# A change to a kernel

A Trainium2 kernel in raw Bass. Each change is traced through the code before it is run; then its result is given, and at the end why.

## The inputs

From the reference program:

~~~python
kernel_name = 'mk_flamingo_gated_d1_seqx_r8_b656b7'
~~~

The reference program's inputs, by name, type and shape:

~~~text
x: float32 [32, 100, 256]
ctx_2048: float32 [32, 1444, 256]
g_xattn: float32 [1]
g_ffn: float32 [1]
L0_xattn_Wq: float32 [256, 256]
L0_xattn_bq: float32 [256]
L0_xattn_Wk: float32 [256, 256]
L0_xattn_bk: float32 [256]
L0_xattn_Wv: float32 [256, 256]
L0_xattn_bv: float32 [256]
L0_xattn_Wo: float32 [256, 256]
L0_xattn_bo: float32 [256]
L0_ffn_Wr: float32 [256, 12]
L0_ffn_br: float32 [12]
L0_ffn_w1: float32 [12, 256, 640]
L0_ffn_b1: float32 [12, 640]
L0_ffn_w2: float32 [12, 640, 256]
L0_ffn_b2: float32 [12, 256]
L0_ffn_Wp1: float32 [256, 128]
L0_ffn_bp1: float32 [128]
L0_ffn_Wp2: float32 [128, 1]
L0_ffn_bp2: float32 [1]
~~~

## The kernel

This version passes the check below. Parts that the changes do not touch are left out, as marked.

~~~python
import concourse.bass as bass
from concourse import mybir
from contextlib import ExitStack
F32 = mybir.dt.float32
F32R = mybir.dt.float32r
I32 = mybir.dt.int32
U32 = mybir.dt.uint32
ALU = mybir.AluOpType
ACT = mybir.ActivationFunctionType
AX = mybir.AxisListType
B, SQ, D, T = 32, 100, 256, 1444
NH, HD = 16, 16
KD = D // 128
NT = (T + 127) // 128
TW = [min(128, T - 128 * i) for i in range(NT)]
TPC = 4
NC = NT // TPC
CW = [sum(TW[TPC * j:TPC * j + TPC]) for j in range(NC)]
NP = NH // 2
UH = 4
MAXES = NC * NH
VW = HD + 1
SCALE = 1.0 / float(HD) ** 0.5
EPS = 1e-5
NE, TOPK, FF = 12, 3, 640
FM = FF // 128
RT = 128
RESULTS = 2
WX = KD * FF + FM
WW = WX + FM * D
ROOM = (4 * NE * WW + 31) // 32 * 32
TILES = (B * SQ * TOPK + NE * (RT - 1)) // RT
REGION = B * SQ + RT
XW = D + NE + 1
SLOTS = B * SQ
NCMP = (B * SQ + RT - 1) // RT
AT_XQ, AT_MAX, AT_NEG, AT_SCORE, AT_PV, AT_POST = -5, 6, 18, 20, 21, 33
FIRST, LAST = AT_XQ - 5, NT * (B - 1) + AT_POST + 13
PROBS = 10
WIDE = NT * (B - 1) + 13
SINGLE = NT * (B - 2) + 6
SMALL = {AT_XQ: "xq", AT_XQ + 1: "qt", AT_NEG: "nm", AT_POST: "ut", AT_POST + 1: "at", AT_POST + 2: "o",
         AT_POST + 4: "xt", AT_POST + 5: "lg", AT_POST + 9: "px"}
CONST_SLOT = 3
def batch_at(g, offset):
    return (g - offset) // NT if (g - offset) % NT == 0 and 0 <= g - offset < NT * B else None
def tile_at(g, offset):
    return divmod(g - offset, NT) if 0 <= g - offset < NT * B else (None, None)
def small_jobs(g):
    jobs = [(kind, batch_at(g, at)) for at, kind in SMALL.items() if batch_at(g, at) is not None]
    jobs.sort(key=lambda job: job[0] != "nm")
    return jobs + [("const", 0)] * (g == CONST_SLOT)
def visit_of(tile):
    return tile // 2 if tile < SINGLE else SINGLE // 2 + tile - SINGLE
SMALL_NO = {job: n for n, job in enumerate(job for g in range(FIRST, LAST) for job in small_jobs(g))}
def wait(eng, sem, value):
    if not isinstance(value, int) or value > 0:
        eng.wait_ge(sem, value)
def program(nc, x, ctxT, g_xattn, g_ffn, wqT, bq, wkT, bk, wvT, bv, woT, bo, wr, br,
            w1, b1, w2, b2, wp1, bp1, wp2, bp2, out):
    xs = nc.dram_tensor("rows_by_expert", [NE * REGION, XW], F32, kind="Internal").ap()
    ys = nc.dram_tensor("results_by_token", [1 + (2 * RESULTS - 1) * SLOTS + TILES * RT, D], F32, kind="Internal").ap()
    x1s = nc.dram_tensor("after_attention", [B, SQ, D], F32, kind="Internal").ap()
    qd = nc.dram_tensor("queries", [2, 32, 2 * KD, 4, SQ], F32, kind="Internal").ap()
    with ExitStack() as ctx:
        table = ctx.enter_context(nc.sbuf_tensor("table", [128, 3 * TILES + NE], I32))
        wexp = ctx.enter_context(nc.sbuf_tensor("wexp", [128, NE + 1], F32))
        first = (nc.sbuf_base + 31) // 32 * 32
        w_all = nc.alloc_sbuf_tensor_at("w_all", [128, NE, WW], F32, offset=first)
        b2_w = nc.alloc_sbuf_tensor_at("b2_w", [128, NE + 1, D], F32, offset=first + ROOM)
        attention(nc, x, ctxT, g_xattn, wqT, bq, wkT, bk, wvT, bv, woT, bo, wr, br,
                  xs, ys, x1s, qd, table, wexp, w_all, b2_w, w1, b1, w2, b2)
        experts(nc, xs, ys, x1s, table, wexp, w_all, b2_w, g_ffn, wp1, bp1, wp2, bp2, out)
def attention(nc, x, ctxT, g_xattn, wqT, bq, wkT, bk, wvT, bv, woT, bo, wr, br,
              xs, ys, x1s, qd, table, wexp, w_all, b2_w, w1, b1, w2, b2):
    with ExitStack() as ctx:
        def sb(name, shape, dt=F32):
            return ctx.enter_context(nc.sbuf_tensor(name, shape, dt))
        def pb(name, shape):
            return ctx.enter_context(nc.psum_tensor(name, shape, F32))
        def sem(name):
            return ctx.enter_context(nc.semaphore(name))
# ... lines 83 to 87 left out
        q_stack = {p: sb(f"q_stack{p}", [97, NP, 2 * SQ], F32R) for p in (2, 0)}
        v_ones = [sb("v_ones0", [128, NT, NH, VW])]
        k_stack = [sb(f"k_stack{p}", [97, NP, T], F32R) for p in range(2)]
        w_qo = sb("w_qo", [128, 2, KD, D])
# ... lines 92 to 103 left out
        kth = sb("kth", [SQ, TOPK, NE])
        base = sb("base", [SQ, NE])
        slots_i = sb("slots_i", [SQ, TOPK, NE], I32)
        slots = sb("slots", [SQ, TOPK, NE])
# ... lines 108 to 113 left out
        tail = ctx_raw[:].rearrange("p k c -> p (k c)")
        zero_rows, ones_wide = tail[:, 0:XW], tail[0:SQ, 272:400]
        tile_no_i, tile_no = tail[:, 400:400 + TILES].bitcast(I32), tail[:, 500:500 + TILES]
        full_i, full = tail[:, 600:600 + NCMP].bitcast(I32), tail[:, 640:640 + NCMP]
# ... lines 118 to 141 left out
        x1 = sb("x1", [SQ, D])
# ... lines 143 to 202 left out
        q_stacked = sem("q_stacked")
        max_done = sem("max_done")
        max_read = sem("max_read")
        neg_max_ready = sem("neg_max_ready")
        max_row_in = sem("max_row_in")
        score_done = sem("score_done")
        exp_done = sem("exp_done")
        pv_done = sem("pv_done")
        pv_read = sem("pv_read")
        res_loaded = sem("res_loaded")
# ... lines 213 to 231 left out
        cleared = sem("cleared")
        res_cleared = sem("res_cleared")
        pool_own = sem("pool_own")
        experts_in = sem("experts_in")
        N_WEIGHTS, N_CONST, ROW = 9, 8 + NE + TOPK, 76
        k0 = [128 * TPC * j for j in range(NC)]
        def stack_keys(eng, b, j, o, some):
            for q in some:
                dst = k_stack[b % 2][:, 4 * o + q, k0[j]:k0[j] + CW[j]].bitcast(F32)
                src = k_hl[32 * q:32 * q + 32, o, :, 0:CW[j]].bitcast(F32)
                eng.dma_start(dst[0:64, :], src).then_inc(k_stacked[j][o], 16)
                eng.dma_start(dst[64:96, :], src[:, 1, :]).then_inc(k_stacked[j][o], 16)
        N_TAIL = 4
        results = [ys[1 + SLOTS * k:1 + SLOTS * (k + 1), :].rearrange("(p i) d -> p i d", p=128)
                   for k in range(RESULTS)]
        def clear_pads(eng, some):
            eng.wait_ge(pad_ready, 1)
            for e in some:
                row = eng.value_load(table[0:1, 3 * TILES + e:3 * TILES + e + 1], min_val=0,
                                     max_val=NE * REGION - RT)
                eng.dma_start(xs[bass.ds(row, RT), :].rearrange("(r p) d -> p r d", p=128),
                              zero_rows.unsqueeze(1).broadcast_to([128, RT // 128, XW])).then_inc(cleared, 16)
        drain_banks = [score_ps[0], score_ps[1], v_ps, k_ps]
        def banks_of(n):
            return 2 if n < UH * (WIDE - AT_SCORE) + 4 else 4
        def score_bank(n):
            return score_ps[n % 2] if n < UH * (WIDE - AT_SCORE) else drain_banks[n % 4]
        block = ctx.enter_context(nc.Block())
        @block.sync
        def _(sp):
            def load_ctx(c):
                b, j = divmod(c, NC)
                wait(sp, ctx_split, c)
                sp.dma_start(ctx_raw[:, :, 0:CW[j]], ctxT[b][:, :, k0[j]:k0[j] + CW[j]]).then_inc(ctx_in, 16)
            def load_experts(some):
                for e in some:
                    sp.dma_start(w_all[:, e, 0:KD * FF].rearrange("p (k f) -> p k f", k=KD), w1[e]).then_inc(experts_in, 16)
                    sp.dma_start(w_all[:, e, KD * FF:WX], b1[e]).then_inc(experts_in, 16)
                    sp.dma_start(w_all[:, e, WX:WW].rearrange("p (m d) -> p m d", m=FM), w2[e]).then_inc(experts_in, 16)
# ... lines 271 to 283 left out
            for g in range(FIRST, LAST):
# ... lines 285 to 289 left out
                for j in range(NC):
                    for o in range(KD):
# ... lines 292 to 294 left out
                        wait(sp, k_read, KD * (NC * b + j) + o + 1)
                        wait(sp, score_done, UH * (NT * (b - 2) + TPC * (j + 1)))
                        stack_keys(sp, b, j, o, (0, 1) if g < AT_SCORE else (0, 1, 2, 3))
                b = batch_at(g, AT_XQ + 3)
# ... lines 299 to 305 left out
                if b is not None:
                    wait(sp, q_written, 16 * 4 * (b + 1))
                    wait(sp, score_done, NT * UH * (b - 2))
                    if b < 3:
                        sp.wait_ge(stack_ready, b + 1)
# ... lines 311 to 330 left out
                if b is not None:
                    wait(sp, small_read, SMALL_NO["o", b] + 1)
                    sp.dma_start(x1s[b], x1[:]).then_inc(x1_stored, 16)
                if g == NT * B:
                    sp.wait_ge(v_done, NT * B)
                    sp.wait_ge(k_done, KD * NC * B)
                    for j in range(NC):
                        for o in range(KD):
                            sp.wait_ge(k_stacked[j][o], 16 * 8 * B)
                    load_experts(range(0, 3))
                if g == NT * (B - 1) + AT_PV + 1:
                    sp.wait_ge(score_done, UH * NT * (B - 1))
                    sp.wait_ge(max_done, NH * NC * (B - 1))
                    sp.wait_ge(pv_done, visit_of(NT * (B - 1) - 1) + 1)
                    load_experts(range(3, 10))
                if g == NT * B + AT_PV - 1:
                    sp.wait_ge(score_done, UH * NT * B)
                    sp.wait_ge(max_done, NH * NC * B)
                    load_experts(range(10, NE))
                    sp.dma_start(b2_w[:, 0:NE, :], b2.partition_broadcast(128)).then_inc(experts_in, 16)
            clear_pads(sp, range(0, NE, 2))
            sp.wait_ge(x1_stored, 16 * B)
            sp.wait_ge(cleared, 16 * NE)
            sp.wait_ge(res_cleared, 16 * RESULTS)
            sp.wait_ge(experts_in, 16 * (3 * NE + 1))
        @block.gpsimd
        def _(pool):
            pool.memset(zero[:], 0.0).then_inc(const_ready, 1)
            pool.memset(ident[:], 0.0).then_inc(pool_setup, 1)
            pool.wait_ge(pool_setup, 1)
            pool.affine_select(out=ident[:], in_=ident[:], compare_op=ALU.not_equal, fill=1.0, base=0,
                               pattern=[[-1, 128]], channel_multiplier=1).then_inc(const_ready, 1)
            pool.memset(half[:], -0.5).then_inc(const_ready, 1)
            pool.memset(eps[:], EPS).then_inc(const_ready, 1)
            pool.wait_ge(const_ready, 4)
            def constants():
# ... lines 367 to 369 left out
                pool.wait_ge(pool_setup, 3)
                pool.affine_select(out=tri[:], in_=tri[:], compare_op=ALU.is_gt, fill=0.0, base=0,
                                   pattern=[[1, SQ]], channel_multiplier=-1).then_inc(const_ready, 1)
                pool.affine_select(out=lower[:], in_=lower[:], compare_op=ALU.is_gt, fill=0.0, base=0,
                                   pattern=[[1, NE], [-1, NE]], channel_multiplier=0).then_inc(const_ready, 1)
                for e in range(NE):
                    pool.memset(base[:, e:e + 1], float(e * REGION)).then_inc(const_ready, 1)
                for k in range(TOPK):
                    pool.memset(kth[:, k, :], float(k)).then_inc(const_ready, 1)
                pool.iota(slots_i[:], pattern=[[0, TOPK], [0, NE]], base=1,
                          channel_multiplier=1).then_inc(const_ready, 1)
                pool.memset(counts[:], 0.0).then_inc(counted, 1)
                pool.wait_ge(counted, 1)
            def split(c):
# ... lines 384 to 387 left out
                for k, cols in parts:
                    ins = pool.tensor_tensor(ctx_hi[:, c % 2, k, cols], ctx_raw[:, k, cols],
                                             zero[:].broadcast_to([128, CW[j] // 2]), ALU.add)
                ins.then_inc(ctx_hi_ready, 1)
                wait(pool, ctx_hi_ready, c + 1)
# ... lines 393 to 397 left out
            def inv_std(mv, rstd, ready):
                pool.tensor_tensor(rstd[:, 1:2], mv[:, 1:2], eps[:], ALU.add).then_inc(pool_own, 1)
                n_own[0] += 1
                pool.wait_ge(pool_own, n_own[0])
                pool.tensor_tensor(rstd[:, 0:1], rstd[:, 1:2], half[:], ALU.pow).then_inc(ready, 1)
            for g in range(FIRST, LAST):
# ... lines 404 to 409 left out
                if g == NT * B - 6:
                    pool.wait_ge(ctx_split, NC * B)
                    pool.memset(zero_rows, 0.0).then_inc(tail_consts, 1)
                    pool.memset(ones_wide, 1.0).then_inc(tail_consts, 1)
                    pool.iota(tile_no_i, pattern=[[1, TILES]], base=0, channel_multiplier=0).then_inc(tail_consts, 1)
                    pool.iota(full_i, pattern=[[RT, NCMP]], base=0, channel_multiplier=0).then_inc(tail_consts, 1)
                b = batch_at(g, AT_XQ - 2)
                if b is not None:
# ... lines 418 to 439 left out
        def _(act):
            act.wait_ge(weights_in, 16 * N_WEIGHTS)
            act.activation(gate[:], gate_raw[:], ACT.Tanh).then_inc(gate_ready, 1)
            def exps(g, u):
                b, i = tile_at(g, AT_SCORE)
                if b is None:
                    return
                n, tw = UH * (NT * b + i) + u, TW[i]
                wait(act, score_done, n + 1)
                if n >= PROBS:
                    act.wait_ge(pv_done, visit_of((n - PROBS) // UH) + 1)
                act.activation(probs[0:tw, n % PROBS, :], score_bank(n)[0:tw, 0:UH * SQ],
                               ACT.Exp, scale=SCALE).then_inc(exp_done, 1)
# ... lines 453 to 458 left out
            for g in range(FIRST, LAST):
                b = batch_at(g, AT_POST)
                if b is not None:
                    wait(act, pv_done, visit_of(NT * (b + 1) - 1) + 1)
                    act.activation(pv_out[:], pv_ps[:, 0:4 * SQ], ACT.Copy).then_inc(pv_read, 1)
                exps(g, 0)
# ... lines 465 to 480 left out
                if b is not None:
                    wait(act, small_done, SMALL_NO["nm", b] + 1)
                    wait(act, max_row_in, 16 * b)
                    act.activation(neg_max_rows[:], small_ps[0:NH, 0:SQ], ACT.Copy).then_inc(small_read, 1)
                exps(g, 1)
                b = batch_at(g, AT_XQ + 2)
# ... lines 487 to 504 left out
                if b is not None:
# ... lines 506 to 508 left out
                    if b >= 2:
                        act.wait_ge(pv_done, visit_of(NT * (b - 2) + i) + 1)
                    act.activation(v_ones[b % 2][0:TW[i], i, :, 0:HD],
                                   v_ps[0:TW[i], 0:D].rearrange("p (h d) -> p h d", h=NH),
                                   ACT.Copy).then_inc(v_read, 1)
                exps(g, 3)
# ... lines 515 to 521 left out
                if b is not None:
                    wait(act, logits_ready, b + 1)
                    act.activation(pexp[:], logits[:], ACT.Exp, bias=small[:, 0:1],
                                   accum_out=small[:, 1:2]).then_inc(pexp_ready, 1)
                b = batch_at(g, AT_POST + 9)
                if b is not None:
                    wait(act, topv_ready, b + 1)
                    act.activation(ew[:], topv[:], ACT.Exp, bias=small[:, 3:4],
                                   accum_out=small[:, 4:5]).then_inc(ew_ready, 1)
                if g in (NT * B, NT * B + 10):
                    act.wait_ge(tail_consts, N_TAIL)
                    act.dma_start(results[g > NT * B], zero_rows[:, 0:D].unsqueeze(1).broadcast_to(
                        [128, SLOTS // 128, D])).then_inc(res_cleared, 16)
            clear_pads(act, range(1, NE, 2))
        @block.vector
        def _(dve):
            own = [0]
            def link(ins):
                own[0] += 1
                ins.then_inc(setup, 1)
                dve.wait_ge(setup, own[0])
# ... lines 543 to 547 left out
            def set_stack(p):
                dve.memset(q_stack[p][:].bitcast(F32), 0.0).then_inc(stack_ready, 1)
            def set_ones(p):
                link(dve.memset(v_ones[p][:, :, :, HD:VW], 1.0))
                link(dve.memset(v_ones[p][:, NT - 1], 0.0))
                link(dve.memset(v_ones[p][0:TW[NT - 1], NT - 1, :, HD:VW], 1.0))
                dve.sem_inc(v_ones_set, 1)
            n_chain = [0]
            def maxes(g, c):
                b, s = tile_at(g, AT_MAX)
                if b is None:
                    return
                m, j, h = MAXES * b + UH * s + c, s // TPC, UH * (s % TPC) + c
                wait(dve, max_done, m + 1)
                dve.tensor_reduce(max_part[b % 2][:, h, j:j + 1], max_ps[m % 2][0:SQ, 0:CW[j]], AX.X,
                                  ALU.max).then_inc(max_read, 1)
            def then_chain(ins):
                n_chain[0] += 1
                ins.then_inc(dve_own, 1)
            def after_chain():
                dve.wait_ge(dve_own, n_chain[0])
            p_other = pr[:].unsqueeze(1).broadcast_to([SQ, NE, NE])
            p_self = pr[:].unsqueeze(2).broadcast_to([SQ, NE, NE])
            for g in range(FIRST, LAST):
                if g == AT_XQ + 1:
                    set_ones(0)
                    set_stack(0)
                if g == CONST_SLOT - 1:
                    dve.wait_ge(weights_in, 16 * N_WEIGHTS)
                    link(dve.tensor_copy(bv_wide[:, 0, :], bv_c[:, 0:1].broadcast_to([128, SQ])))
                    dve.tensor_copy(bv_wide[:, 1, :], bv_c[:, 1:2].broadcast_to([128, SQ])).then_inc(bias_ready, 1)
                if g == CONST_SLOT + 2:
                    set_stack(1)
# ... lines 581 to 624 left out
                if b is not None:
                    wait(dve, ew_ready, b + 1)
                    then_chain(dve.reciprocal(small[:, 5:6], small[:, 4:5]))
                    wait(dve, small_done, SMALL_NO["px", b] + 1)
                    dve.tensor_tensor(place[:], small_ps[0:SQ, 0:NE], base[:], ALU.add).then_inc(small_read, 1)
                b = batch_at(g, AT_POST + 11)
                if b is not None:
# ... lines 632 to 768 left out
            def step(ins):
                n_tail[0] += 1
                ins.then_inc(tail_own, 1)
                dve.wait_ge(tail_own, n_tail[0])
            def wide(ap, shape, axis):
                return ap.unsqueeze(axis).broadcast_to(shape)
            dve.wait_ge(tail_consts, N_TAIL)
            dve.wait_ge(pv_done, visit_of(NT * B - 1) + 1)
            step(dve.tensor_copy(tile_no, tile_no_i))
            step(dve.tensor_copy(full, full_i))
# ... lines 779 to 805 left out
        def _(pe):
            def scores(g, u):
# ... lines 808 to 819 left out
                for p in range(2):
                    ins = pe.matmul(score_bank(n)[0:TW[i], 2 * SQ * p:2 * SQ * (p + 1)],
                                    k_stack[b % 2][:, 2 * u + p, 128 * i:128 * i + TW[i]],
                                    q_stack[b % 3][:, 2 * u + p, :], start=True, stop=True)
                ins.then_inc(score_done, 1)
            def maxes(g, c):
                b, s = tile_at(g, AT_MAX)
# ... lines 827 to 835 left out
                pe.matmul(max_ps[m % 2][0:SQ, 0:CW[j]],
                          q_stack[b % 3][0:96, h // 2, SQ * (h % 2):SQ * (h % 2) + SQ],
                          k_stack[b % 2][0:96, h // 2, k0[j]:k0[j] + CW[j]],
                          start=True, stop=True).then_inc(max_done, 1)
            def values(g, k):
                b, i = tile_at(g, 0)
                if b is None:
                    return
                tw, keys = TW[i], slice(128 * (i % TPC), 128 * (i % TPC) + TW[i])
                if k == 0:
                    wait(pe, v_read, NT * b + i)
                for p, (w, c) in enumerate(((w_hi, ctx_hi), (w_lo, ctx_hi), (w_hi, ctx_lo))):
                    ins = pe.matmul(v_ps[0:tw, 0:D], c[:, (NC * b + i // TPC) % 2, k, keys], w[:, 1, k, :],
                                    start=(k == 0 and p == 0), stop=(k == KD - 1 and p == 2))
                if k == KD - 1:
                    ins.then_inc(v_done, 1)
# ... lines 852 to 867 left out
            def times_v(g):
# ... lines 869 to 871 left out
                first = last - 1 if NT * b + last < SINGLE else last
                wait(pe, exp_done, UH * (NT * b + last + 1))
                if first == 0:
                    wait(pe, v_read, NT * (b + 1))
# ... lines 876 to 878 left out
                for i in range(first, last + 1):
                    for u in range(4):
                        n = UH * (NT * b + i) + u
                        for h in range(UH):
                            ins = pe.matmul(pv_ps[32 * h:32 * h + VW, u * SQ:u * SQ + SQ],
                                            v_ones[b % 2][:, i, UH * u + h, :],
                                            probs[:, n % PROBS, h * SQ:h * SQ + SQ],
                                            start=(i == 0 and u == 0), stop=(i == NT - 1), skip_group_check=True)
                ins.then_inc(pv_done, 1)
            def small_job(kind, b):
                wait(pe, small_read, SMALL_NO[kind, b])
                bank = small_ps
                if kind == "xq":
# ... lines 892 to 930 left out
                if kind == "lg":
                    for k in range(KD):
                        ins = pe.matmul(bank[0:SQ, 0:NE], xnT[:, k, :], wr_sb[:, k, :],
                                        start=(k == 0), stop=(k == KD - 1))
                if kind == "px":
                    wait(pe, chosen_ready, b + 1)
                    wait(pe, counted, b + 1)
# ... lines 938 to 942 left out
            for g in range(FIRST, LAST):
                scores(g, 0)
                maxes(g, 0)
                values(g, 0)
                for kind, b in small_jobs(g):
                    if kind == "nm":
                        small_job(kind, b)
                scores(g, 1)
                maxes(g, 1)
# ... lines 952 to 957 left out
                maxes(g, 3)
                for kind, b in small_jobs(g):
                    if kind != "nm":
                        small_job(kind, b)
            pe.wait_ge(small_read, len(SMALL_NO))
            pe.wait_ge(counted, B + 1)
            pe.wait_ge(tail_consts, N_TAIL)
            pe.matmul(small_ps[:, 0:2 * NE], ones_wide, counts[:], start=True, stop=True).then_inc(totals_done, 1)
def experts(nc, xs, ys, x1s, table, wexp, w_all, b2_w, g_ffn, wp1, bp1, wp2, bp2, out):
    with ExitStack() as ctx:
        def sb(name, shape, dt=F32):
            return ctx.enter_context(nc.sbuf_tensor(name, shape, dt))
        def pb(name, shape):
            return ctx.enter_context(nc.psum_tensor(name, shape, F32))
        def sem(name):
            return ctx.enter_context(nc.semaphore(name))
        AHEAD, OUT, SLOTBUFS = 5, 4, 6
        PARTS, TPP = 5, B * SQ // 128
        STORES = [1, 2, 4, 6, 6, 6]
        sb("room_of_weights", [128, ROOM // 4 + (NE + 1) * D])
        ident = sb("ident2", [128, 128])
        spare_i = sb("spare_i", [128, TILES], I32)
        spare = sb("spare", [128, TILES])
        w1_c = [sb(f"w1_c{p}", [128, WX]) for p in range(2)]
        w2_c = [sb(f"w2_c{p}", [128, FM, D]) for p in range(2)]
        x_t = [sb(f"x_t{p}", [128, XW]) for p in range(AHEAD)]
        xT = sb("xT", [128, KD, RT])
        hid = [sb(f"hid{p}", [128, FM, RT]) for p in range(2)]
        y_t = [sb(f"y_t{p}", [128, D]) for p in range(OUT)]
        no_slot = sb("no_slot", [128, 1])
        slot = [sb(f"slot{p}", [128, 1], U32) for p in range(SLOTBUFS)]
        x1 = sb("x1_all", [128, TPP, D])
        arena = w_all[:].rearrange("p e w -> p (e w)")
        res = [arena[:, TPP * D * k:TPP * D * (k + 1)].rearrange("p (i d) -> p i d", d=D) for k in range(RESULTS)]
        sums = arena[:, TPP * D * RESULTS:TPP * D * RESULTS + 3 * PARTS * D]
        pair_sum = sums[:, 0:2 * PARTS * D].rearrange("p (i j d) -> p i j d", i=PARTS, j=2)
        part_sum = sums[:, 2 * PARTS * D:].rearrange("p (i d) -> p i d", i=PARTS)
        of_batch = sb("of_batch", [128, B])
        to_rows = sb("to_rows", [B, 128])
        wp1_sb = sb("wp1_sb", [128, KD, 128])
        bp1_c = sb("bp1_c", [128, 1])
        wp2_c = sb("wp2_c", [128, 1])
        bp2_c = sb("bp2_c", [B, 1])
        gate_raw = sb("gate2_raw", [128, 1])
# ... lines 1002 to 1004 left out
        phi = sb("phi", [B, 5])
        factor = sb("factor", [128, 1])
        xT_ps = pb("xT_ps", [128, KD * RT])
        h_ps = [pb(f"h_ps{c}", [128, 512]) for c in range(FM)]
        y_ps = [pb(f"y_ps{p}", [128, 512]) for p in range(2)]
# ... lines 1010 to 1017 left out
        h_relu = sem("h_relu")
        slot_ready = sem("slot_ready")
        no_slot_ready = sem("no_slot_ready")
        y_done = sem("y_done")
        y_read = sem("y_read")
        y_stored = [sem(f"y_stored{p}") for p in range(OUT)]
        always = sem("always2")
        own_pool = sem("own_pool")
        masks = sem("masks")
        loaded = sem("loaded3")
        x1_in = sem("x1_in")
        res_in = [sem(f"res_in{i}") for i in range(PARTS)]
        res_added = sem("res_added")
        pair_ready = sem("pair_ready")
        part_ready = sem("part_ready")
        pooled_done = sem("pooled_done")
        gate_done = sem("gate_done")
        pooled_ready = sem("pooled_ready")
        hidden_done = sem("hidden_done")
        hidden_ready = sem("hidden_ready")
        phi_done = sem("phi_done")
        phi_in = sem("phi_in")
        exp_ready = sem("exp_ready")
        phi_own = sem("phi_own")
        phi_ready = sem("phi_ready")
        factor_done = sem("factor_done")
        factor_ready = sem("factor_ready")
        final = sem("final")
        stored = sem("stored")
        pool_ps, mlp_ps, phi_ps, factor_ps = h_ps[0], h_ps[1], h_ps[2], h_ps[3]
        outs = [slice(sum(STORES[:i]), sum(STORES[:i + 1])) for i in range(len(STORES))]
        pieces = [slice(TPP // PARTS * i, TPP // PARTS * (i + 1)) for i in range(PARTS)]
        results = [ys[1 + SLOTS * k:1 + SLOTS * (k + 1), :].rearrange("(p i) d -> p i d", i=TPP)
                   for k in range(RESULTS)]
        def on(t):
            return 0 <= t < TILES
        def stored_by(eng, t):
            if t >= 0:
                eng.wait_ge(y_stored[t % OUT], 16 * (t // OUT + 1))
        block = ctx.enter_context(nc.Block())
        @block.gpsimd
        def _(pool):
            pool.memset(ident[:], 0.0).then_inc(own, 1)
            pool.memset(phi[:], 0.0).then_inc(always, 1)
            pool.iota(spare_i[:], pattern=[[128, TILES]], base=1 + RESULTS * SLOTS,
                      channel_multiplier=1).then_inc(consts, 1)
            pool.wait_ge(own, 1)
            pool.affine_select(out=ident[:], in_=ident[:], compare_op=ALU.not_equal, fill=1.0, base=0,
                               pattern=[[-1, 128]], channel_multiplier=1).then_inc(consts, 1)
            pool.memset(of_batch[:], 1.0).then_inc(own_pool, 1)
            pool.memset(to_rows[:], 1.0).then_inc(own_pool, 1)
            pool.wait_ge(own_pool, 2)
            pool.affine_select(out=of_batch[:], in_=of_batch[:], compare_op=ALU.is_ge, fill=0.0, base=0,
                               pattern=[[-4, B]], channel_multiplier=1).then_inc(own_pool, 1)
            pool.wait_ge(own_pool, 3)
            pool.affine_select(out=of_batch[:], in_=of_batch[:], compare_op=ALU.is_ge, fill=0.0, base=3,
                               pattern=[[4, B]], channel_multiplier=-1).then_inc(masks, 1)
            pool.wait_ge(masks, 1)
            pool.affine_select(out=to_rows[:], in_=to_rows[:], compare_op=ALU.is_ge, fill=0.0, base=0,
                               pattern=[[1, 128]], channel_multiplier=-4).then_inc(own_pool, 1)
            pool.wait_ge(own_pool, 4)
            pool.affine_select(out=to_rows[:], in_=to_rows[:], compare_op=ALU.is_ge, fill=0.0, base=3,
                               pattern=[[-1, 128]], channel_multiplier=4).then_inc(masks, 1)
            for t in range(TILES):
                stored_by(pool, t - RESULTS)
                pool.wait_ge(y_read, t + 1)
                pool.indirect_dma_start(
                    out=ys, out_offset=bass.IndirectOffsetOnAxis(ap=slot[t % SLOTBUFS][:], axis=0),
                    in_=y_t[t % OUT][:], in_offset=None,
                    compute_op=ALU.add).then_inc(y_stored[t % OUT], 16)
            for p in range(OUT):
                pool.wait_ge(y_stored[p], 16 * len(range(p, TILES, OUT)))
        @block.sync
        def _(sp):
            def load_rows(t):
                row = sp.value_load(table[0:1, bass.ds(t + TILES, 1)], min_val=0, max_val=NE * REGION - RT)
                wait(sp, xT_done, t - AHEAD + 1)
                wait(sp, slot_ready, t - AHEAD + 1)
                sp.wait_ge(always, 1)
                sp.dma_start(x_t[t % AHEAD][:], xs[bass.ds(row, RT), :]).then_inc(x_in[t % AHEAD], 16)
            for t in range(AHEAD - 1):
                load_rows(t)
            for t in range(TILES):
                if on(t + AHEAD - 1):
                    load_rows(t + AHEAD - 1)
                if t == NE:
                    sp.dma_start(wp1_sb[:], wp1).then_inc(loaded, 16)
                    sp.dma_start(bp1_c[:], bp1).then_inc(loaded, 16)
                    sp.dma_start(wp2_c[:], wp2).then_inc(loaded, 16)
                    sp.dma_start(bp2_c[:], bp2.partition_broadcast(B)).then_inc(loaded, 16)
                    sp.dma_start(gate_raw[:], g_ffn.partition_broadcast(128)).then_inc(loaded, 16)
                    sp.dma_start(x1[:], x1s.rearrange("b (q i) d -> (b q) i d", i=TPP)).then_inc(x1_in, 16)
            sp.wait_ge(w1_ready, TILES)
            sp.wait_ge(w2_ready, TILES)
            for p in range(OUT):
                sp.wait_ge(y_stored[p], 16 * len(range(p, TILES, OUT)))
            for i in range(PARTS):
                for k in range(RESULTS):
                    sp.dma_start(res[k][:, pieces[i], :], results[k][:, pieces[i], :]).then_inc(res_in[i], 16)
            for i in range(len(outs)):
                sp.wait_ge(final, i + 1)
                sp.dma_start(out.rearrange("b (q i) d -> (b q) i d", i=TPP)[:, outs[i], :],
                             x1[:, outs[i], :]).then_inc(stored, 16)
            sp.wait_ge(stored, 16 * len(outs))
        @block.scalar
        def _(act):
            def copy_w1(t):
                expert = act.value_load(table[0:1, bass.ds(t, 1)], min_val=0, max_val=NE - 1)
                wait(act, h_done, FM * (t - 1))
                act.activation(w1_c[t % 2][:], w_all[:, bass.ds(expert, 1), 0:WX].rearrange("p o w -> p (o w)"),
                               ACT.Copy).then_inc(w1_ready, 1)
            def x_copy(t):
                act.wait_ge(xT_done, t + 1)
                wait(act, h_done, FM * t)
                act.activation(xT[:].rearrange("p k t -> p (k t)"), xT_ps[:], ACT.Copy).then_inc(xT_ready, 1)
            copy_w1(0)
            x_copy(0)
            copy_w1(1)
            for t in range(TILES):
                for c in range(FM):
                    act.wait_ge(h_done, FM * t + c + 1)
                    if c == 0:
                        act.wait_ge(w1_ready, t + 1)
                        wait(act, y_done, t - 1)
                    act.activation(hid[t % 2][:, c, :], h_ps[c][:, 0:RT], ACT.Relu,
                                   bias=w1_c[t % 2][:, KD * FF + c:KD * FF + c + 1]).then_inc(h_relu, 1)
                if on(t + 1):
                    x_copy(t + 1)
                if on(t + 2):
                    act.wait_ge(h_relu, FM * (t + 1))
                    copy_w1(t + 2)
            act.wait_ge(loaded, 16 * 5)
            act.activation(gate[:], gate_raw[:], ACT.Tanh).then_inc(gate_done, 1)
            act.wait_ge(pooled_done, 1)
            act.activation(pooled[:].rearrange("p k b -> p (k b)"), pool_ps[:, 0:KD * B], ACT.Copy,
                           scale=1.0 / SQ).then_inc(pooled_ready, 1)
            act.wait_ge(hidden_done, 1)
            act.activation(hidden[:], mlp_ps[:, 0:B], ACT.Relu, bias=bp1_c[:]).then_inc(hidden_ready, 1)
            act.wait_ge(phi_done, 1)
            act.activation(phi[:, 3:4], phi_ps[0:B, 0:1], ACT.Identity, bias=bp2_c[:]).then_inc(phi_in, 1)
            act.wait_ge(phi_in, 1)
            act.activation(phi[:, 0:1], phi[:, 3:4], ACT.Exp, scale=-1.0).then_inc(exp_ready, 1)
        @block.vector
        def _(dve):
            n_own = [1]
            def link(ins):
                n_own[0] += 1
                ins.then_inc(own, 1)
                dve.wait_ge(own, n_own[0])
            column = {}
            def places(t):
                column[t] = dve.value_load(table[0:1, bass.ds(t + 2 * TILES, 1)], min_val=0, max_val=NE)
                dve.wait_ge(x_in[t % AHEAD], 16 * (t // AHEAD + 1))
                wait(dve, slot_ready, t)
                of_rows = x_t[t % AHEAD][:, bass.ds(column[t] + D, 1)]
                dve.scalar_tensor_tensor(no_slot[:], of_rows, 0.0, spare[:, t:t + 1],
                                         ALU.is_equal, ALU.mult).then_inc(no_slot_ready, 1)
                dve.wait_ge(no_slot_ready, t + 1)
                stored_by(dve, t - SLOTBUFS)
                dve.scalar_tensor_tensor(slot[t % SLOTBUFS][:], no_slot[:], float(t % RESULTS * SLOTS), of_rows,
                                         ALU.add, ALU.add).then_inc(slot_ready, 1)
            def copy_w2(t):
                expert = dve.value_load(table[0:1, bass.ds(t, 1)], min_val=0, max_val=NE - 1)
                wait(dve, y_done, t - 1)
                dve.tensor_copy(w2_c[t % 2][:].rearrange("p m d -> p (m d)"),
                                w_all[:, bass.ds(expert, 1), WX:WW].rearrange("p o w -> p (o w)")).then_inc(w2_ready, 1)
            dve.wait_ge(own, 1)
            dve.wait_ge(consts, 2)
            link(dve.tensor_copy(spare[:], spare_i[:]))
            link(dve.memset(b2_w[:, NE, :], 0.0))
            places(0)
            copy_w2(0)
            link(dve.tensor_tensor(b2_w[:, 0:NE, :], b2_w[:, 0:NE, :],
                                   wexp[:, 0:NE].unsqueeze(2).broadcast_to([128, NE, D]), ALU.mult))
            for t in range(TILES + 1):
                if on(t + 1):
                    places(t + 1)
                if on(t - 1):
                    wait(dve, slot_ready, t)
                    stored_by(dve, t - 1 - OUT)
                    dve.wait_ge(y_done, t)
                    dve.scalar_tensor_tensor(
                        y_t[(t - 1) % OUT][:], y_ps[(t - 1) % 2][:, 0:D], wexp[:, bass.ds(column[t - 1], 1)],
                        b2_w[:, bass.ds(column[t - 1], 1), :].rearrange("p o d -> p (o d)"),
                        ALU.mult, ALU.add).then_inc(y_read, 1)
                if on(t + 1):
                    copy_w2(t + 1)
            for i in range(PARTS):
                dve.wait_ge(res_in[i], 16 * RESULTS)
                s = pieces[i].start
                dve.tensor_tensor(res[0][:, pieces[i], :], res[0][:, pieces[i], :], res[1][:, pieces[i], :],
                                  ALU.add).then_inc(res_added, 1)
                dve.wait_ge(res_added, i + 1)
                dve.tensor_tensor(pair_sum[:, i], res[0][:, s:s + 2, :], res[0][:, s + 2:s + 4, :],
                                  ALU.add).then_inc(pair_ready, 1)
                dve.wait_ge(pair_ready, i + 1)
                dve.tensor_tensor(part_sum[:, i, :], pair_sum[:, i, 0, :], pair_sum[:, i, 1, :],
                                  ALU.add).then_inc(part_ready, 1)
            dve.wait_ge(exp_ready, 1)
            dve.tensor_scalar(phi[:, 1:2], phi[:, 0:1], 1.0, None, ALU.add).then_inc(phi_own, 1)
            dve.wait_ge(phi_own, 1)
            dve.reciprocal(phi[:, 2:3], phi[:, 1:2]).then_inc(phi_own, 1)
            dve.wait_ge(phi_own, 2)
            dve.tensor_scalar(phi[:, 4:5], phi[:, 2:3], 0.7, -0.8, ALU.is_gt, ALU.mult).then_inc(phi_ready, 1)
            dve.wait_ge(factor_done, 1)
            dve.wait_ge(gate_done, 1)
            dve.tensor_scalar(factor[:], factor_ps[:, 0:1], 1.0, gate[:], ALU.add, ALU.mult).then_inc(factor_ready, 1)
            dve.wait_ge(factor_ready, 1)
            dve.wait_ge(x1_in, 16)
            for piece in outs:
                dve.scalar_tensor_tensor(x1[:, piece, :], res[0][:, piece, :], factor[:], x1[:, piece, :],
                                         ALU.mult, ALU.add).then_inc(final, 1)
        @block.tensor
        def _(pe):
            pe.wait_ge(consts, 2)
            def transpose_x(t):
                pe.wait_ge(x_in[t % AHEAD], 16 * (t // AHEAD + 1))
                wait(pe, xT_ready, t)
                for k in range(KD):
                    ins = pe.transpose(xT_ps[:, k * RT:k * RT + RT], x_t[t % AHEAD][:, 128 * k:128 * k + 128], ident[:])
                ins.then_inc(xT_done, 1)
            transpose_x(0)
            for t in range(TILES + 1):
                if on(t):
                    pe.wait_ge(w1_ready, t + 1)
                    pe.wait_ge(xT_ready, t + 1)
                    for c in range(FM):
                        wait(pe, h_relu, FM * (t - 1) + c + 1)
                        for k in range(KD):
                            ins = pe.matmul(h_ps[c][:, 0:RT], w1_c[t % 2][:, k * FF + 128 * c:k * FF + 128 * c + 128],
                                            xT[:, k, :], start=(k == 0), stop=(k == KD - 1))
                        ins.then_inc(h_done, 1)
                if on(t + 1):
                    transpose_x(t + 1)
                if on(t - 1):
                    pe.wait_ge(w2_ready, t)
                    pe.wait_ge(h_relu, FM * t)
                    wait(pe, y_read, t - 2)
                    for m in range(FM):
                        ins = pe.matmul(y_ps[(t - 1) % 2][:, 0:D], hid[(t - 1) % 2][:, m, :], w2_c[(t - 1) % 2][:, m, :],
                                        start=(m == 0), stop=(m == FM - 1))
                    ins.then_inc(y_done, 1)
            pe.wait_ge(masks, 2)
            pe.wait_ge(h_relu, FM * TILES)
            for i in range(PARTS):
                pe.wait_ge(res_added, i + 1)
                for k in range(KD):
                    pe.matmul(pool_ps[:, k * B:k * B + B], res[0][:, pieces[i].stop - 1, 128 * k:128 * k + 128],
                              of_batch[:], start=(i == 0 and k == 0), stop=False, skip_group_check=True)
                pe.wait_ge(part_ready, i + 1)
                for k in range(KD):
                    ins = pe.matmul(pool_ps[:, k * B:k * B + B], part_sum[:, i, 128 * k:128 * k + 128], of_batch[:],
                                    start=False, stop=(i == PARTS - 1), skip_group_check=True)
            ins.then_inc(pooled_done, 1)
            pe.wait_ge(pooled_ready, 1)
            pe.wait_ge(loaded, 16 * 5)
            for k in range(KD):
                ins = pe.matmul(mlp_ps[:, 0:B], wp1_sb[:, k, :], pooled[:, k, :], start=(k == 0), stop=(k == KD - 1))
            ins.then_inc(hidden_done, 1)
            pe.wait_ge(hidden_ready, 1)
            pe.matmul(phi_ps[0:B, 0:1], hidden[:], wp2_c[:], start=True, stop=True).then_inc(phi_done, 1)
            pe.wait_ge(phi_ready, 1)
            pe.matmul(factor_ps[:, 0:1], to_rows[:], phi[:, 4:5], start=True, stop=True).then_inc(factor_done, 1)
def kernel(**inputs):
# ... lines 1282 to 1284 left out
    def halves(a):
        return a.reshape(-1, 128, a.shape[-1]).transpose(1, 0, 2)
# ... lines 1287 to 1306 left out
    args = [nc.dram_tensor(k, v.shape, F32, kind="ExternalInput").ap() for k, v in arrays.items()]
    names = [k[3:] for k in arrays]
    out = nc.dram_tensor("out", [B, SQ, D], F32, kind="ExternalOutput").ap()
    program(nc, out=out, **dict(zip(names, args)))
    r = run_bass_kernel_spmd(nc, [arrays], core_ids=[0])
    return r.results[0]["out"]
~~~

## The check

Each version is built for the chip and then run in the instruction-level simulator with its race detector on. The run must end, and the outputs must be finite and agree with the reference within bounds. A version can fail by a data race, a semaphore race, a deadlock, NaN or inf, wrong values, a read of memory that it has not written, or a refusal by the build. The simulator fills memory that was never written with NaN and refuses most reads of bytes that still belong to an earlier tile.

## Change 1, to the kernel above

~~~diff
--- before.py
+++ after.py
@@ -339,9 +339,6 @@
                             sp.wait_ge(k_stacked[j][o], 16 * 8 * B)
                     load_experts(range(0, 3))
                 if g == NT * (B - 1) + AT_PV + 1:
-                    sp.wait_ge(score_done, UH * NT * (B - 1))
-                    sp.wait_ge(max_done, NH * NC * (B - 1))
-                    sp.wait_ge(pv_done, visit_of(NT * (B - 1) - 1) + 1)
                     load_experts(range(3, 10))
                 if g == NT * B + AT_PV - 1:
                     sp.wait_ge(score_done, UH * NT * B)
~~~

### Trace

1. The single hunk is in `sync`, at `g == NT * (B - 1) + AT_PV + 1`. It removes three waits: `score_done`, `max_done` and `pv_done`. `load_experts(range(3, 10))` stays. The DMAs it issues write `w_all[:, 3..9, :]` and increment `experts_in`. No shape, count or allocation changes.

2. Numbers. NT = 12, NC = 3, B = 32, so the site is g = 372 + 22 = 394. The removed thresholds were score_done 4·12·31 = 1488, max_done 16·3·31 = 1488, and pv_done visit_of(371) + 1. SINGLE = 12·30 + 6 = 366, so visit_of(371) = 183 + 5 = 188 and the threshold was 189. All three mean that batch 30 is finished.

3. Which bytes are written? WX = 2·640 + 5 = 1285 and WW = 1285 + 5·256 = 2565, so one expert takes 10260 bytes per partition. Experts 3 to 9 cover bytes 30780 to 102600 from `first`. `alloc_sbuf_tensor_at` places `w_all` at the `sbuf_base` taken before `attention` allocates, so it lies over the attention tensors.

4. Which attention tensors lie there? After the buffers of lines 83 to 87 (left out) come q_stack2 and q_stack0 at 8·200·4 = 6400 bytes each, v_ones0 at 12·16·17·4 = 13056, and k_stack0 at 8·1444·4 = 46208, then k_stack1. The first four total 72064. With about 30 KiB in front, they end near 102600, which roughly matches the split: load 3..9 covers nearly all of them, and load 10..11, with its own waits, covers the rest. Even with zero bytes in front, k_stack0 spans 25856 to 72064 and meets the write. The exact start is not printed, but the overlap holds for any plausible prefix.

5. Who still reads these? Batch 30 has b % 2 = 0 and b % 3 = 0, so its scores read `k_stack[0]` and `q_stack[0]`, and its `times_v` reads `v_ones[0]`. Batch 31 uses `k_stack[1]`, `q_stack[1]` and `v_ones[1]`. Batch 30's last tile, 371, is scored at g = 371 + 20 = 391, and its PV visit falls at about g = 392 by AT_PV = 21. Batch 30's maxes end at g = 377.

6. Does an earlier SP wait cover this? At g = 384 SP waits `v_done` 384. PE makes that increment in values(383, 1), when scores stand at tile 363. `k_done` and `k_stacked` speak of key building: the stacking of batch 31 waits score_done up to 4·(12·29 + 12) = 1440, the end of batch 29. Tiles 364 to 371 of batch 30 are still open. The maxes of batch 30 are issued before that v_done, and the Trainium skill's TensorE page states that matmuls start and complete in program order, so the removed max_done wait is indeed covered.

7. Could a later SP wait between 384 and 394 cover the rest? Lines 311 to 330 are left out. The row of negated maxima for batch 31 belongs to AT_NEG, g = 390. If SP waits for its read, that reaches PE only after `scores(390, 0)`, tile 370. Tile 371 and the PV visits of 370 and 371 come later.

8. The printed store `x1s[b]` waits small_read of ("o", b). For b = 30 that job is at g = 360 + 35 = 395, after the load site; for b = 29 it is at 383. The batch 29 value does not reach tile 371. The move of `pv_ps` for b = 30 is on ACT at g = 393, and its consumer is the "ut" job on PE, so no printed SP line before the load site depends on it.

9. Do later waits help? `score_done` UH·NT·B and `max_done` at g = 404 come after the DMAs are issued. `experts_in` is waited only at the end, so it orders the loads before the experts phase and not after PE's reads. ScalarE and PE have no wait on SP that would hold batch 30's reads in front of these writes.

10. Deadlock: removing waits adds no cycle. The semaphore counts are unchanged. Wrong values are possible if expert weights land under `k_stack[0]` or `v_ones[0]` while PE reads, but the missing order itself is present on every schedule.

11. Weighing: the DMA writes of experts 3..9 against PE reads of `k_stack[0]`, `q_stack[0]` and `v_ones[0]` for batch 30 have no printed ordering line left. The residual doubt is a left-out SP wait. The forecast is a data race reported in SBUF.

Verdict before the run: it fails with a data race (chance of passing: 12 in 100).

### Result

The version failed with a data race.

~~~text
RaceCondition: Single-core race (core 0)
WRITE(w_all_49) without proper synchronization with prior op READ(q_stack0) which is PE instruction #14527, but this WRITE is only synchronized with PE instructions through #14502. The current op is SDMA packets on HWDGE queue of SP (qSPDynamicHW) engines 0,1,2,3,4,5,6,7,8,9,10,11,12,13,14,15 (#1995 on engine 0).
Prior Instruction I-37086 :  PE Matmult wait:S[exp_done]>=1481 out=[dt.float32@score_ps0_set:[[512, 36], [1, 200]]] in=[dt.float32r@q_stack0_set:[[1600, 97], [1, 200]], dt.float32r@k_stack0_set+1408:[[11552, 97], [1, 36]]] start_tensor_calc=True stop_tensor_calc=True tile_size=(128, 64) tile_position=(0, 0) 
Current Instruction I-2774 :  SP DMACopy out=[dt.float32@w_all_49_set+8980:[[30780, 128], [1, 1280]]] in=[dt.float32@in_w2_set+491520:[[1280, 128], [1, 1280]]] queue=qSPDynamicHW mode=Copy oob_is_err=True cce_op=AluOpType.bypass single_packet=False ant_dge_precooked=True  update:S[experts_in]+=16
~~~

## Trying a fix

Steps 5, 7 and 11 found it. PE #14527 is score 1484, tile 371 (`k_stack0+1408`, 36 keys, `exp_done>=1481`); I-2774 writes `w_all_49_set+8980`, expert 3's `w2`. The removed `pv_done` threshold, 189, covers batch 30's scores, maxes and PV on in-order PE; the other two waits stay removed.

~~~diff
--- before.py
+++ after.py
@@ -340,4 +340,5 @@
                     load_experts(range(0, 3))
                 if g == NT * (B - 1) + AT_PV + 1:
+                    sp.wait_ge(pv_done, visit_of(NT * (B - 1) - 1) + 1)
                     load_experts(range(3, 10))
                 if g == NT * B + AT_PV - 1:
~~~

The PV visit of tile 371 waits for `exp_done` 1488, so it follows all of batch 30's scores; its maxes were issued earlier on PE. Its completion therefore closes the reads of `q_stack0`, `k_stack0` and `v_ones0` before experts 3 to 9 land. The threshold 189 is the one that passed before, so no new deadlock is expected. The small risk is a left-out reader ordered only by one of the two waits still absent. Chance of passing: 96 in 100.

The patched version passed the check.

The run confirms that `pv_done` 189 alone orders the loads of experts 3 to 9 after batch 30's reads, without the other two waits; the patched version was not run on a chip. The patch cures the fault by supplying a real order. It gives up one of the three removed lines, so SP again waits there for the value products of tile 371.

## Why change 1 failed

The Trainium skill's architecture page gives the deciding rule: engines run in parallel and synchronize only through semaphores, and unsynchronized access to the same memory is a real hazard. SP's loop index orders nothing on PE. Before the change, the three removed waits protected these reads; the last alone is enough, since matmuls complete in program order. A chip could overwrite operands before PE reads them; actual corruption there is not run.

The trace in hindsight. The forecast was right. Steps 5 to 7 decided it: batch 30 reads `q_stack[0]`, tile 371 is scored at g = 391, and the g = 384 waits reach PE only when scores stand at tile 363.

Step 4's "about 30 KiB in front" was a guess, since part of the allocations is left out. The message confirms overlap with `q_stack0` and fits that guess, but gives no base. Step 7 rested on left-out SP lines. The message settles that they do not order SP as far as the score of tile 371. Overlap with `k_stack[0]` and `v_ones[0]` is likely but not named in the message.

Step 6 found the `max_done` wait covered by an earlier one. The patched version also does without `score_done`, because the PV visit of tile 371 comes after that tile's scores.

To carry over. When waits in front of a DMA into memory laid over earlier buffers are removed, find the last accesses, reads and writes, of each buffer beneath it and check whether a remaining semaphore wait reaches past them. An equal or later loop index on the issuing engine gives no order. On an engine that completes its compute work in order, one wait on its last compute access covers the earlier compute accesses of that engine, but not the DMAs it issued.
